# A change to a kernel

A Trainium2 kernel in raw Bass. Each change is traced through the code before it is run; then its result is given, and at the end why.

## The inputs

From the reference program:

~~~python
kernel_name = 'mk_audio_tower_d1_tok_audfeat512_r4_2a58a2'
~~~

The reference program's inputs, by name, type and shape:

~~~text
x: float32 [128, 750, 32]
L0_tok_W: float32 [512, 128]
L0_tok_b: float32 [128]
L0_attn_Wq: float32 [8, 128, 64]
L0_attn_Wk: float32 [8, 128, 64]
L0_attn_Wv: float32 [8, 128, 128]
L0_attn_Wlt: float32 [1024, 128]
L0_ffn_Wr: float32 [128, 8]
L0_ffn_br: float32 [8]
L0_ffn_W1: float32 [8, 128, 512]
L0_ffn_b1: float32 [8, 512]
L0_ffn_W2: float32 [8, 512, 128]
L0_ffn_b2: float32 [8, 128]
~~~

## The kernel

This version passes the check below. Parts that the changes do not touch are left out, as marked.

~~~python
from contextlib import ExitStack
import concourse.bass as bass
from concourse import mybir
ALU = mybir.AluOpType
ACT = mybir.ActivationFunctionType
F32 = mybir.dt.float32
F32R = mybir.dt.float32r
I32 = mybir.dt.int32
AX_X = mybir.AxisListType.X
P = 128
B, L, FEAT = 128, 750, 32
PATCH, STRIDE = 16, 8
S = (L - PATCH) // STRIDE + 1
D = 128
H, E = 8, 64
NE, FF = 8, 512
FC = FF // P
EPS = 1e-5
T = B * S
ROW = STRIDE * FEAT
NROW = S + 1
KC = ROW // P
GB = 4
NG = B // GB
GT = GB * S
HH = H // 2
UN = 2 * GB
LAG_S, LAG_T, LAG_TK, LAG_M, LAG_V = 1, 2, 3, 4, 8
CT = 512
NCH = T // CT
RT = CT // P
NT = T // P
# ... lines 33 to 50 stand in the diff
        return
    eng.wait_ge(sem, value)
# ... lines 53 to 57 left out
def exists(g):
    return not isinstance(g, int) or 0 <= g < NG
def build(nc, x, tok_w, tok_b, wq, wk, wv, wlt, wr, br, w1, b1, w2, b2, out):
# ... lines 61 to 66 stand in the diff
    with ExitStack() as ctx, nc.allow_non_contiguous_dma("biases once"):
        def sb(name, shape, dt=F32, stack=ctx):
            return stack.enter_context(nc.sbuf_tensor(name, shape, dt))
        def sem(name):
# ... lines 71 to 77 stand in the diff
        wlt_l = sb("wlt_l", [P, AC, D], F32R)
        w1_h = sb("w1_h", [D, NE * FF], F32R)
        w1_l = sb("w1_l", [D, NE * FF], F32R)
        loading = ExitStack()
        w2room = sb("w2room", [P, NE, WB], stack=loading)
        loading.close()
# ... lines 84 to 94 left out
        hch0 = sb("hch0", [D, CT])
        first = ExitStack()
        tokw = sb("tokw", [P, 2 * KC, D], stack=first)
# ... lines 98 to 111 left out
        xnT = sb("xnT", [D, 2, GT], stack=first)
        xn_h = sb("xn_h", [D, GT], F32R, stack=first)
        xn_l = sb("xn_l", [D, GT], F32R, stack=first)
        xtok_h = sb("xtok_h", [S, 2, GB, D], F32R, stack=first)
        xtok_l = sb("xtok_l", [S, 2, GB, D], F32R, stack=first)
        z = sb("z", [D, 2, GB, H, S], stack=first)
        peak = sb("peak", [S, 2, HH], stack=first)
        cent = sb("cent", [S, 2, HH, S], stack=first)
        expo = sb("expo", [S, 2, HH, S], stack=first)
        total = sb("total", [S, 2, HH], stack=first)
        inv = sb("inv", [S, 2, HH], stack=first)
        prob = sb("prob", [S, 2, HH, S], stack=first)
        probT_h = sb("probT_h", [S, 2, HH, S], F32R, stack=first)
        probT_l = sb("probT_l", [S, 2, HH, S], F32R, stack=first)
# ... lines 126 to 128 left out
        val = sb("val", [D, 2, GB, HH, S], stack=first)
        w1last_a = w2room[:].rearrange("p e n -> p (e n)")[:, 2 * H * GT:2 * H * GT + NE // 2 * FF]
# ... lines 131 to 136 stand in the diff
        second = ExitStack()
        arow = [arow0, sb("arow1", [P, RT, H * D], stack=second)]
        hch = [hch0, sb("hch1", [D, CT], stack=second)]
        aT_h = sb("aT_h", [P, TURNS, CT], F32R, stack=second)
        aT_l = sb("aT_l", [P, TURNS, CT], F32R, stack=second)
        h1 = sb("h1", [D, 2, CT], stack=second)
        sqB = sb("sqB", [D, CT], stack=second)
        hcB = sb("hcB", [D, CT], stack=second)
        varB = sb("varB", [P, RT], stack=second)
        rstdB = sb("rstdB", [P, 2, RT], stack=second)
        lg = sb("lg", [P, RT, NE], stack=second)
        eq = sb("eq", [P, RT, NE], stack=second)
        key = sb("key", [P, RT, NE], stack=second)
        one1 = sb("one1", [P, RT, NE], stack=second)
        one2 = sb("one2", [P, RT, NE], stack=second)
        mask = sb("mask", [P, RT, NE], F32R, stack=second)
        place = sb("place", [P, RT, NE], stack=second)
        top = sb("top", [P, 8, RT], stack=second)
        base = sb("base", [P, NE], stack=second)
        posf = sb("posf", [P, 2, RT], stack=second)
# ... lines 157 to 164 stand in the diff
        holds = sb("holds", [P, NE], stack=second)
        jump = sb("jump", [P, NE], stack=second)
        tile_no = sb("tile_no", [TILES, 1], stack=second)
        past = sb("past", [TILES, NE], stack=second)
        jumps = sb("jumps", [TILES, NE], stack=second)
        ahead = sb("ahead", [TILES, 1], stack=second)
        entry = sb("entry", [TILES, 2], stack=second)
        second.close()
        third = ExitStack()
        tin = sb("tin", [P, XRING, TR, ROWW], stack=third)
# ... lines 175 to 177 left out
        x_h = sb("x_h", [D, 2, TT], F32R, stack=third)
        x_l = sb("x_l", [D, 2, TT], F32R, stack=third)
        hid_h = sb("hid_h", [P, FC, TT], F32R, stack=third)
        hid_l = sb("hid_l", [P, FC, TT], F32R, stack=third)
# ... lines 182 to 187 stand in the diff
        count_ps, hc_ps = bank[5], bank[6]
        var_ps = count_ps[:, 192:192 + RT]
        cum_ps, ntile_ps, row_ps = res_ps[:, 0:NE], res_ps[:, 64:64 + NE], hc_ps[0:1, 0:2 * TILES]
        xt_ps, hid_ps, y_ps, yt_ps = bank[0], bank[1:5], bank[5:7], bank[7]
        ws_small, ws_tok, ws_qk, ws_v, ws_lt, ws_1, ws_2 = (sem(n) for n in (
            "ws_small", "ws_tok", "ws_qk", "ws_v", "ws_lt", "ws_1", "ws_2"))
        cs = sem("cs")
        qkT_done, qkT_kept, pair_done, pair_kept = (sem(n) for n in ("qkT_done", "qkT_kept", "pair_done", "pair_kept"))
        split_v, split_lt, high_kept, low_kept, split_c = (sem(n) for n in (
            "split_v", "split_lt", "high_kept", "low_kept", "split_c"))
        ws_b1, ws_last, w1_based, ws_b2 = (sem(n) for n in ("ws_b1", "ws_last", "w1_based", "ws_b2"))
        x_in = [sem("x_in0"), sem("x_in1")]
        xT_done, xT_kept, h_done, h_kept, h_out = (sem(n) for n in ("xT_done", "xT_kept", "h_done", "h_kept", "h_out"))
        hc_done, sq_kept, hcs_kept, var_done, var_kept, rstd_kept, diag_kept, spread_done = (sem(n) for n in (
            "hc_done", "sq_kept", "hcs_kept", "var_done", "var_kept", "rstd_kept", "diag_kept", "spread_done"))
        xnT_kept, xnh_kept, xnl_kept, xn_done, xtokh_kept, xtokl_kept = (sem(n) for n in (
            "xnT_kept", "xnh_kept", "xnl_kept", "xn_done", "xtokh_kept", "xtokl_kept"))
        z_done, z_kept = sem("z_done"), sem("z_kept")
        score_done, peak_kept, cent_kept, exp_kept, total_kept, inv_kept = (sem(n) for n in (
            "score_done", "peak_kept", "cent_kept", "exp_kept", "total_kept", "inv_kept"))
        prob_kept, probT_done, probTh_kept, probTl_kept = (sem(n) for n in (
            "prob_kept", "probT_done", "probTh_kept", "probTl_kept"))
        mix_done, mixh_kept, mixl_kept, val_done, val_kept = (sem(n) for n in (
            "mix_done", "mixh_kept", "mixl_kept", "val_done", "val_kept"))
        val_out = [sem("val_out0"), sem("val_out1")]
        a_in = [sem("a_in0"), sem("a_in1")]
        aT_done, aTh_kept, aTl_kept, proj_done, h1_kept = (sem(n) for n in (
            "aT_done", "aTh_kept", "aTl_kept", "proj_done", "h1_kept"))
        hc2_done, sq2_kept, hcs2_kept, var2_done, var2_kept, rstd2_kept = (sem(n) for n in (
            "hc2_done", "sq2_kept", "hcs2_kept", "var2_done", "var2_kept", "rstd2_kept"))
        lg_done, route, mask_kept, gap_kept, gapexp_kept, count_done, posi_kept = (sem(n) for n in (
            "lg_done", "route", "mask_kept", "gap_kept", "gapexp_kept", "count_done", "posi_kept"))
        tok_done, trow_kept, res_done, res_kept, goal_kept = (sem(n) for n in (
            "tok_done", "trow_kept", "res_done", "res_kept", "goal_kept"))
# ... lines 222 to 234 stand in the diff
        block = ctx.enter_context(nc.Block())
        mm = nc.tensor.matmul
        def three(dst, wh, wl, vh, vl, start, stop):
            mm(dst, wh, vh, start=start, stop=False)
            mm(dst, wh, vl, start=False, stop=False)
            return mm(dst, wl, vh, start=False, stop=stop)
# ... lines 241 to 262 left out
        def blocks(eng, total, size, step):
            for n in range(size):
                step(n, 0, n)
            with eng.Fori(1, total // size) as i:
                for q in range(size):
                    step(size * i + q, i, q)
            for n in range(total // size * size, total):
                step(n, n // size, n % size)
        def tiles(eng, step):
            for n in range(XRING):
                step(n, 0, n)
            with eng.Fori(1, (TILES - 2) // XRING) as i:
                for q in range(XRING):
                    step(XRING * i + q, i, q)
            for n in range((TILES - 2) // XRING * XRING, TILES + 1):
                step(n, n // XRING, n % XRING)
        def is_tile(n):
            return not isinstance(n, int) or 0 <= n < TILES
# ... lines 281 to 284 left out
        def lay_pads(eng, experts):
            eng.wait_ge(padi_kept, 1)
# ... lines 287 to 293 stand in the diff
        def first_part_over(eng):
            eng.wait_ge(h_out, 16 * NG)
            for half in (0, 1):
                eng.wait_ge(val_out[half], 16 * NG)
        @block.sync
        def _(sp):
            def load_x(g, i, q):
                at_least(sp, xT_done, KC * (g - 1))
                if isinstance(g, int):
                    src = x_rows[g * GB:(g + 1) * GB, 0:NROW * ROW]
                else:
                    src = x_rows[bass.ds(g * GB, GB), 0:NROW * ROW]
                sp.dma_start(xin[:, q], src.rearrange("b (r c) -> r b c", c=ROW)).then_inc(x_in[q], 16)
            def store_h(g):
                at_least(sp, h_kept, g + 1)
                dst = h_dram[:, g * GT:(g + 1) * GT] if isinstance(g, int) else h_dram[:, bass.ds(g * GT, GT)]
                sp.dma_start(dst, hT[:]).then_inc(h_out, 16)
            def load_a(c, i, q):
                at_least(sp, aT_done, AC * (c - 1))
                at_least(sp, h1_kept, c - 1)
                if isinstance(c, int):
# ... lines 315 to 321 stand in the diff
            sp.dma_start(wv_raw, wv.rearrange("h d f -> d h f")).then_inc(ws_v, 16)
            load_x(1, 0, 1)
            store_h(0)
            def step(g, k, i, q):
# ... lines 326 to 330 left out
                if isinstance(g, int) and g == NG - 1 and k == 0:
                    sp.wait_ge(low_kept, NE)
                    for half in (0, 1):
                        sp.wait_ge(val_out[half], 16 * (CT // GT + 1))
                    load_a(0, 0, 0)
                gv, h = back(g, k, LAG_V)
                if h % HH == HH - 1 and exists(gv):
                    half = h // HH
                    at_least(sp, val_kept, H * gv + h + 1)
                    dst = ax_in[gv * GB:(gv + 1) * GB] if isinstance(gv, int) else ax_in[bass.ds(gv * GB, GB)]
                    sp.dma_start(dst[:, :, half * HH:(half + 1) * HH, :].rearrange("b f h i -> f b (h i)"),
                                 val[:, half].rearrange("f b h i -> f b (h i)")).then_inc(val_out[half], 16)
            steps_first(sp, step)
# ... lines 344 to 357 stand in the diff
                at_least(sp, hid_done, FC * (n - 1))
                for half, src in ((0, w1_h), (1, w1_l)):
                    sp.dma_start(w1t[:, q % 2, half].bitcast(F32),
                                 src[:, bass.ds(e * FF, FF)].bitcast(F32)).then_inc(w1_in[q % 2], 16)
            def load_w2(n, q):
                e = sp.value_load(whosei[0:1, bass.ds(n, 1)], min_val=0, max_val=NE - 1)
                at_least(sp, part_done, FC * (n - 1))
                sp.dma_start(w2t[:, q % 2].bitcast(F32), w2s[:].rearrange("p e n -> p (e n)")[:, bass.ds(e * WB, WB)].bitcast(F32)
# ... lines 366 to 374 stand in the diff
            sp.wait_ge(h1_kept, NCH)
            sp.wait_ge(low_kept, 2 * NE)
            sp.wait_ge(ws_b2, 16)
            lay_pads(sp, range(0, NE, 2))
            sp.wait_ge(table, 1)
# ... lines 380 to 402 stand in the diff
            def const(ins):
                count[0] += 1
# ... lines 405 to 407 left out
            const(pool.memset(average[:], 1.0 / D))
# ... lines 409 to 413 left out
            const(pool.affine_select(out=ident[:], in_=ident[:], compare_op=ALU.not_equal, fill=1.0, base=0,
                                     pattern=[[-1, P]], channel_multiplier=1))
            const(pool.affine_select(out=center[:], in_=center[:], compare_op=ALU.not_equal, fill=1.0 - 1.0 / D,
                                     base=0, pattern=[[-1, P]], channel_multiplier=1))
            const(pool.affine_select(out=before[:], in_=before[:], compare_op=ALU.is_gt, fill=0.0, base=0,
                                     pattern=[[1, P]], channel_multiplier=-1))
# ... lines 420 to 425 left out
            def scale_prob(g, k):
# ... lines 427 to 430 left out
                nc.gpsimd.tensor_tensor(prob[:, k % 2], expo[:, k % 2],
                                        inv[:, k % 2].unsqueeze(2).to_broadcast([S, HH, S]), ALU.mult).then_inc(prob_kept, 1)
            def root(g):
                at_least(pool, var_kept, g + 1)
                at_least(pool, diag_kept, g)
                nc.gpsimd.tensor_tensor(rstdA[:], varA[:], power[0:S, :], ALU.pow).then_inc(rstd_kept, 1)
# ... lines 437 to 442 left out
            def step(g, k, i, q):
# ... lines 444 to 459 left out
                if isinstance(g, int) and g == 1:
# ... lines 461 to 463 left out
                    at = slice(k * FF, (k + 1) * FF)
# ... lines 465 to 475 left out
            def lay(ins):
                laid[0] += 1
                ins.then_inc(goal_kept, 1)
                pool.wait_ge(goal_kept, laid[0])
            lay(pool.iota(base[:], pattern=[[ROOM, NE]], base=0, channel_multiplier=0,
# ... lines 481 to 487 stand in the diff
            lay(pool.iota(tile_no[:], pattern=[[0, 1]], base=0, channel_multiplier=1,
                          allow_small_or_imprecise_dtypes=True))
# ... lines 490 to 500 stand in the diff
                at_least(pool, mask_kept, c - 1)
                nc.gpsimd.tensor_tensor(rstdB[:, q], varB[:], power[:], ALU.pow).then_inc(rstd2_kept, 1)
            def set_goals(c, q):
                pool_waits((scattered[q], 16 * 2 * RT * (c // 2) if isinstance(c, int) else 8 * 2 * RT * (c - q)))
                nc.gpsimd.tensor_copy(trow[:, q, :, :, D:D + 1].bitcast(I32), goal[:].unsqueeze(3)).then_inc(goal_kept, 1)
                pool_waits((goal_kept, LAID + 2 * c + 1))
                nc.gpsimd.tensor_scalar(goal[:], goal[:], float(CT), None, ALU.add).then_inc(goal_kept, 1)
            def scatter(c, q, choice):
                if choice == 0:
                    pool_waits((goal_kept, LAID + 2 * c + 2), (trow_kept, c + 1), (posi_kept, c + 1))
                for r in range(RT):
                    pool.indirect_dma_start(
                        out=sorted_dram, out_offset=bass.IndirectOffsetOnAxis(ap=posi[:, q, choice, r:r + 1], axis=0),
                        in_=trow[:, q, choice, r], in_offset=None).then_inc(scattered[q], 16)
            def chunk(c, i, q, more):
                after_first = not isinstance(c, int) or c > 0
                root2(c, q)
                if after_first:
                    for choice in (0, 1):
                        scatter(c - 1, 1 - q, choice)
                set_goals(c, q)
                if isinstance(c, int) and c in (1, 2):
                    for e in range(4 * c - 4, 4 * c):
                        low_w(w2raw[:, e, :, 1], w2split[:, e, :, 0], w2split[:, e, :, 1], NE + e)
# ... lines 525 to 545 stand in the diff
            act.dma_start(tokb[:], tok_b.rearrange("(d o) -> d o", o=1)).then_inc(ws_small, 16)
            act.dma_start(raw[:, 0:H * E], wq.rearrange("h d e -> d h e")).then_inc(ws_qk, 16)
# ... lines 548 to 552 left out
            def keep_xT(g, c):
                at_least(act, xT_done, KC * g + c + 1)
                at_least(act, h_done, g)
                A(xT[:, c], front_ps[c][:, 0:GB * NROW].rearrange("p (b r) -> p b r", b=GB), ACT.Copy).then_inc(xT_kept, 1)
            def keep_h(g):
# ... lines 558 to 560 left out
                A(hT[:], front_ps[0][:, 0:GT], ACT.Identity, bias=tokb[:]).then_inc(h_kept, 1)
            def keep_sq(g):
                at_least(act, hc_done, g + 1)
                at_least(act, var_done, g)
                A(sqA[:], front_ps[1][:, 0:GT], ACT.Square).then_inc(sq_kept, 1)
            def keep_hc(g):
                at_least(act, xnT_kept, g)
                A(hcA[:], front_ps[1][:, 0:GT], ACT.Copy).then_inc(hcs_kept, 1)
            def keep_xnh(g, q):
# ... lines 570 to 572 left out
                A(xn_h[:], xnT[:, q], ACT.Copy).then_inc(xnh_kept, 1)
            def keep_xtokh(g, q):
                at_least(act, xn_done, g + 1)
                at_least(act, mix_done, UN * (g - 1))
                A(xtok_h[:, q], front_ps[1][0:S, :].rearrange("t (b d) -> t b d", b=GB), ACT.Copy).then_inc(xtokh_kept, 1)
            def keep_z(g, h, q):
                at_least(act, z_done, H * g + h + 1)
                at_least(act, score_done, UN * (g - 1))
                A(z[:, q, :, h, :], front_ps[h % 2][:, 0:GT].rearrange("d (b j) -> d b j", b=GB),
                  ACT.Copy).then_inc(z_kept, 1)
# ... lines 583 to 592 left out
            def step(g, k, i, q):
                more = exists(g + 1)
                gt, kt = back(g, k, LAG_TK)
                if exists(gt):
# ... lines 597 to 599 left out
                    A(probT_h[:, kt % 2], probT_ps[kt % 2][0:S, 0:GT].rearrange("j (h i) -> j h i", h=HH),
                      ACT.Copy).then_inc(probTh_kept, 1)
# ... lines 602 to 608 left out
                def exponentials():
                    if exists(g):
# ... lines 611 to 613 left out
                        A(expo[:, k % 2], cent[:, k % 2], ACT.Exp, scale=1.0 / E).then_inc(exp_kept, 1)
                def keep_mix():
                    gm, km = back(g, k, LAG_M)
                    if exists(gm):
                        n = UN * gm + km
                        half, b = km // GB, km % GB
                        at_least(act, mix_done, n + 1)
                        at_least(act, val_done, H * gm + HH * half - HH)
                        A(mix_h[:, half * HH:(half + 1) * HH, b, :],
                          mix_ps[:, 0:GT].rearrange("d (h i) -> d h i", h=HH), ACT.Copy).then_inc(mixh_kept, 1)
# ... lines 624 to 634 left out
                if exists(gv):
                    a = H * gv + h
                    half = h // HH
# ... lines 638 to 640 left out
                    A(val[:, half, :, h % HH, :], val_ps[:, 0:GT].rearrange("f (b i) -> f b i", b=GB),
                      ACT.Copy).then_inc(val_kept, 1)
# ... lines 643 to 650 left out
                if isinstance(g, int) and g == 1:
                    act.wait_ge(w1_based, k + 1)
                    A(w1_h[:, k * FF:(k + 1) * FF], raw[:, k * FF:(k + 1) * FF], ACT.Copy).then_inc(high_kept, 1)
            steps_first(act, step)
            first_part_computed(act)
            def keep_aTh(c, j):
# ... lines 657 to 659 left out
                A(aT_h[:, j % TURNS], turn_ps[j % TURNS][:], ACT.Copy).then_inc(aTh_kept, 1)
            def keep_sq2(c):
                at_least(act, hc2_done, c + 1)
                at_least(act, var2_done, c)
                A(sqB[:], hc_ps[:], ACT.Square).then_inc(sq2_kept, 1)
                at_least(act, tok_done, c)
                A(hcB[:], hc_ps[:], ACT.Copy).then_inc(hcs2_kept, 1)
            def keep_trow(c, q):
                at_least(act, tok_done, c + 1)
                at_least(act, rstd2_kept, c + 1)
                at_least(act, scattered[q], 16 * 2 * RT * (c // 2) if isinstance(c, int) else 8 * 2 * RT * (c - q))
                act.wait_ge(goal_kept, SETUP)
                for r in range(RT):
# ... lines 673 to 682 stand in the diff
            for j in range(AC):
                keep_aTh(0, j)
            def chunk(c, i, q, more):
                for j in range(AC):
                    if more:
                        keep_aTh(c + 1, j)
# ... lines 689 to 695 stand in the diff
                    if isinstance(c, int) and c in (1, 2) and j >= AC - 4:
                        act.wait_ge(ws_2, 16 * NE)
                        e = 4 * c + j - AC
                        A(w2split[:, e, :, 0], w2raw[:, e, :, 1], ACT.Copy).then_inc(high_kept, 1)
            steps_second(act, chunk)
            lay_pads(act, range(1, NE, 2))
            def keep_x(n, q):
                at_least(act, xt_done, n + 1)
                at_least(act, hid_done, FC * (n - 1))
                A(x_h[:, q % 2], xt_ps[:], ACT.Copy).then_inc(xh_kept, 1)
            def keep_hid(n, f):
                at_least(act, hid_done, FC * n + f + 1)
                at_least(act, part_done, FC * (n - 1) + f + 1)
                A(hid_h[:, f], hid_ps[f][:], ACT.Relu).then_inc(hidh_kept, 1)
            def keep_yT(m, b):
                at_least(act, part_done, FC * (m + 1))
                at_least(act, yt_done, m - 1)
                A(yT[:, b], y_ps[b][:], ACT.Identity, bias=b2t[:, b:b + 1]).then_inc(yT_kept, 1)
            keep_x(0, 0)
            def tile(n, i, q):
# ... lines 716 to 722 left out
                if is_tile(n + 1):
                    keep_x(n + 1, q + 1)
# ... lines 725 to 730 stand in the diff
            dve.wait_ge(cs, 9)
            for j in range(4):
# ... lines 733 to 741 left out
            def keep_var(g):
                at_least(dve, var_done, g + 1)
                at_least(dve, rstd_kept, g)
                V.tensor_scalar(varA[:], front_ps[0][0:S, 0:GB], EPS, None, ALU.add).then_inc(var_kept, 1)
            def keep_diag(g):
                at_least(dve, rstd_kept, g + 1)
                at_least(dve, spread_done, g)
                V.tensor_tensor(diag[:], ident[0:S, 0:S].unsqueeze(1).to_broadcast([S, GB, S]),
                                rstdA[:].unsqueeze(2).to_broadcast([S, GB, S]), ALU.mult).then_inc(diag_kept, 1)
# ... lines 751 to 781 left out
            def step(g, k, i, q):
                gs, ks = back(g, k, LAG_S)
                if exists(gs):
                    n = UN * gs + ks
                    at_least(dve, exp_kept, n + 1)
                    V.tensor_reduce(total[:, ks % 2], expo[:, ks % 2], AX_X, ALU.add).then_inc(total_kept, 1)
# ... lines 788 to 816 left out
                if exists(gm):
                    n = UN * gm + km
                    half, b = km // GB, km % GB
                    at_least(dve, mixh_kept, n + 1)
                    V.tensor_tensor(mix_l[:, half * HH:(half + 1) * HH, b, :],
                                    mix_ps[:, 0:GT].rearrange("d (h i) -> d h i", h=HH),
                                    mix_h[:, half * HH:(half + 1) * HH, b, :].bitcast(F32),
# ... lines 824 to 827 left out
                if isinstance(g, int) and g == 0:
# ... lines 829 to 836 left out
            def keep_h1(c, i, q):
                at_least(dve, proj_done, AC * (c + 1))
                if isinstance(c, int):
                    dve.wait_ge(a_in[q], 32 * (c // 2 + 1))
# ... lines 841 to 847 stand in the diff
                V.tensor_scalar(varB[:], var_ps, EPS, None, ALU.add).then_inc(var2_kept, 1)
            step_no = [0]
# ... lines 850 to 854 left out
            def take_logits(c, q):
# ... lines 856 to 860 left out
                link(c, V.tensor_tensor(lg[:], lg[:], brs[:].unsqueeze(1).to_broadcast([P, RT, NE]), ALU.add))
# ... lines 862 to 872 left out
            def chosen(c):
                at_least(dve, count_done, c)
                V.tensor_tensor(mask[:], one1[:], one2[:], ALU.add).then_inc(mask_kept, 1)
# ... lines 876 to 881 left out
            def rows_of(c, q):
                at_least(dve, count_done, c + 1)
                dve.wait_ge(goal_kept, SETUP)
# ... lines 885 to 924 left out
            weigh(NCH - 1)
            rows_of(NCH - 1, (NCH - 1) % 2)
            done = [0]
            def then(ins):
                done[0] += 1
                ins.then_inc(route, 1)
                dve.wait_ge(route, NR * NCH + done[0])
            V.tensor_copy(padi[:], base[0:1, :]).then_inc(padi_kept, 1)
            then(V.tensor_tensor(held[:], base[:], ebase[:], ALU.subtract))
            V.tensor_scalar(holds[0:MOST], held[0:MOST], starts[0:MOST, 0:1], None, ALU.is_gt).then_inc(holds_kept, 1)
            dve.wait_ge(counted, 1)
            then(V.tensor_tensor(past[:], tile_no[:].to_broadcast([TILES, NE]), cum_ps[0:TILES], ALU.is_ge))
            then(V.tensor_scalar(jump[:], ntile_ps, -float(TT), float(ROOM), ALU.mult, ALU.add))
            then(V.tensor_reduce(ahead[:], past[:], AX_X, ALU.add))
            then(V.tensor_scalar(entry[:, 0:1], ahead[:], float(NE - 1), None, ALU.min))
# ... lines 940 to 946 stand in the diff
            def low_x(n, q):
                at_least(dve, xh_kept, n + 1)
                V.tensor_tensor(x_l[:, q % 2], xt_ps[:], x_h[:, q % 2].bitcast(F32), ALU.subtract).then_inc(xl_kept, 1)
            def low_hid(n, f):
                at_least(dve, hidh_kept, FC * n + f + 1)
                V.scalar_tensor_tensor(hid_l[:, f], hid_ps[f][:], 0.0, hid_h[:, f].bitcast(F32),
# ... lines 953 to 959 stand in the diff
            def tile(n, i, q):
                if is_tile(n):
# ... lines 962 to 965 left out
                if is_tile(n):
                    low_hid(n, 3)
# ... lines 968 to 973 stand in the diff
            def turn_x(g, c, i, q):
                at_least(pe, z_kept, H * g - 1 + c)
# ... lines 976 to 981 left out
            def embed(g):
                n = 0
                for c in range(KC):
                    at_least(pe, xT_kept, KC * g + c + 1)
                    for late in (0, 1):
                        ins = mm(front_ps[0][:, 0:GT], tokw[:, late * KC + c], xT[:, c, :, late:late + S],
# ... lines 988 to 998 left out
            def spread(g):
                at_least(pe, diag_kept, g + 1)
                mm(front_ps[0][:, 0:GT], ones[0:S, :], diag[:], start=True, stop=True).then_inc(spread_done, 1)
# ... lines 1002 to 1041 left out
            def step(g, k, i, q):
                more = exists(g + 1)
                if exists(g):
                    n = UN * g + k
                    half, b = k // GB, k % GB
# ... lines 1047 to 1097 left out
            def turn_a(c, j, q):
                m = AC * c + j
                if j == 0:
                    if isinstance(c, int):
                        pe.wait_ge(a_in[q], 32 * (c // 2 + 1))
                    else:
                        pe.wait_ge(a_in[q], 16 * (c - q + 2))
# ... lines 1105 to 1116 left out
            def centre2(c, q):
                at_least(pe, h1_kept, c + 1)
                at_least(pe, hcs2_kept, c)
                mm(hc_ps[:], center[:], h1[:, q], start=True, stop=True).then_inc(hc2_done, 1)
# ... lines 1121 to 1178 left out
            pe.wait_ge(trow_kept, NCH)
# ... lines 1180 to 1182 left out
            pe.wait_ge(entries_kept, 1)
# ... lines 1184 to 1187 left out
            pe.wait_ge(table, 1)
            pe.wait_ge(posi_kept, NCH)
            pe.wait_ge(trow_kept, NCH)
            pe.wait_ge(res_kept, NCH)
# ... lines 1192 to 1213 left out
            def turn_y(m, b):
# ... lines 1215 to 1218 left out
                ins.then_inc(yt_done, 1)
# ... lines 1220 to 1244 left out
def kernel(**inputs):
# ... lines 1246 to 1250 left out
    arrays, args = {}, []
    for name in _INS:
# ... lines 1253 to 1259 stand in the diff
~~~

## The check

Each version is built for the chip and then run in the instruction-level simulator with its race detector on. The run must end, and the outputs must be finite and agree with the reference within bounds. A version can fail by a data race, a semaphore race, a deadlock, NaN or inf, wrong values, a read of memory that it has not written, or a refusal by the build. The simulator fills memory that was never written with NaN and refuses most reads of bytes that still belong to an earlier tile.

## Change 1, to the kernel above

~~~diff
--- before.py
+++ after.py
@@ -33,18 +33,21 @@
 TURNS = 4
 LAG_P = 2
 AC = H * D // P
-ROWW = D + 4
+ROWW = D + 2
 TT = 512
 TR = TT // P
 ROOM = T + TT
 TILES = 2 * T // TT + NE - 1
 SPARE_ROW = NE * ROOM
-SORTED_ROWS = SPARE_ROW + TT
-OUT_ROWS = T + TT
+SPARE = NE - 1
+SORTED_ROWS = SPARE_ROW + SPARE * TT
+CEIL = -(-SPARE * TR * ROWW // D)
+Y_ROWS = 2 * T + (NE + SPARE) * TT
+FIN = 4
 MOST = T // TT
 XRING = 4
 WB = FC * 2 * D
-SETUP = 9
+SETUP = 11
 assert 2 * T % TT == 0 and T % CT == 0 and GT <= 512 and HH * S == GT and H * S * D == S * H * D
 def at_least(eng, sem, value):
     if isinstance(value, int) and value <= 0:
@@ -61,6 +64,7 @@
     ax_dram = nc.dram_tensor("ax_scratch", (T * H * D,), F32, kind="Internal").ap()
     h_dram = nc.dram_tensor("h_scratch", (D, T), F32, kind="Internal").ap()
     sorted_dram = nc.dram_tensor("sorted_scratch", (SORTED_ROWS, ROWW), F32, kind="Internal").ap()
+    y_dram = nc.dram_tensor("y_scratch", (Y_ROWS, D), F32, kind="Internal").ap()
     ax_in = ax_dram.rearrange("(b f h i) -> b f h i", f=D, h=H, i=S)
     ax_rows = ax_dram.rearrange("(t c) -> t c", c=H * D)
     x_rows = x.rearrange("b l f -> b (l f)")
@@ -71,7 +75,7 @@
             return ctx.enter_context(nc.semaphore(name))
         ident = sb("ident", [P, P])
         center = sb("center", [P, P])
-        average = sb("average", [P, P])
+        average = sb("average", [P, 1])
         ones = sb("ones", [P, P])
         before = sb("before", [P, P])
         wlt_h = sb("wlt_h", [P, AC, D], F32R)
@@ -131,6 +135,7 @@
         w1last = (w1last_a, w1last_b[:])
         wv_raw = val[:].rearrange("d a b h i -> d (a b h i)")[:, 0:H * D].rearrange("d (h f) -> d h f", h=H)
         first.close()
+        h1tok = sb("h1tok", [P, NT, D])
         padi = sb("padi", [1, NE], I32)
         whosei = sb("whosei", [1, TILES], I32)
         wherei = sb("wherei", [1, TILES], I32)
@@ -157,8 +162,9 @@
         posi = sb("posi", [P, 2, 2, RT], I32, stack=second)
         goal = sb("goal", [P, 2, RT], stack=second)
         trow = sb("trow", [P, 2, 2, RT, ROWW], stack=second)
-        res = sb("res", [P, 2, RT, D], stack=second)
-        blank = sb("blank", [P, TR, ROWW], stack=second)
+        blank = sb("blank", [P, NE, TR, ROWW], stack=second)
+        spare_rows = h1tok[:, NT - CEIL:NT].rearrange("p n d -> p (n d)")[:, 0:SPARE * TR * ROWW].rearrange(
+            "p (k r w) -> p k r w", k=SPARE, r=TR)
         ebase = sb("ebase", [P, NE], stack=second)
         held = sb("held", [P, NE], stack=second)
         starts = sb("starts", [P, 1], stack=second)
@@ -182,6 +188,10 @@
         yT = sb("yT", [D, 2, TT], stack=third)
         ytok = sb("ytok", [P, 2, TR, D], stack=third)
         third.close()
+        fourth = ExitStack()
+        yin = sb("yin", [P, FIN, 2, RT, D], stack=fourth)
+        osb = sb("osb", [P, FIN, RT, D], stack=fourth)
+        fourth.close()
         bank = [ctx.enter_context(nc.psum_tensor(f"bank{i}", [P, 512], F32)) for i in range(8)]
         front_ps, score_ps, probT_ps, mix_ps, val_ps = bank[0:2], bank[2:4], bank[4:6], bank[6], bank[7]
         turn_ps, proj_ps, tok_ps, res_ps = (bank[0], bank[1], bank[4], bank[7]), bank[2], bank[3], bank[3]
@@ -222,13 +232,16 @@
         scattered = [sem("scattered0"), sem("scattered1")]
         passed, counted, entries_kept, listed = (sem(n) for n in ("passed", "counted", "entries_kept", "listed"))
         padi_kept, holds_kept = sem("padi_kept"), sem("holds_kept")
-        table, pads_in, spares_in, dump_in = (sem(n) for n in ("table", "pads_in", "spares_in", "dump_in"))
-        res_out = [sem("res_out0"), sem("res_out1")]
+        table, pads_in, spares_in = (sem(n) for n in ("table", "pads_in", "spares_in"))
         tile_in = [sem(f"tile_in{i}") for i in range(XRING)]
         w1_in, w2_in = ([sem(f"{n}{i}") for i in (0, 1)] for n in ("w1_in", "w2_in"))
         xt_done, xh_kept, xl_kept = (sem(n) for n in ("xt_done", "xh_kept", "xl_kept"))
         hid_done, hidh_kept, hidl_kept, part_done = (sem(n) for n in ("hid_done", "hidh_kept", "hidl_kept", "part_done"))
-        yT_kept, yt_done, ytok_kept, added = (sem(n) for n in ("yT_kept", "yt_done", "ytok_kept", "added"))
+        yT_kept, yt_done, ytok_kept = (sem(n) for n in ("yT_kept", "yt_done", "ytok_kept"))
+        y_out = [sem("y_out0"), sem("y_out1")]
+        y_in = [sem(f"y_in{i}") for i in range(FIN)]
+        sum1_kept, sum2_kept = sem("sum1_kept"), sem("sum2_kept")
+        out_sent = [sem(f"out_sent{i}") for i in range(FIN)]
         Z_FIRST = {5: (1,), 6: (3,), 7: (6,)}
         Z_THEN = {4: (0,), 5: (2,), 6: (4, 5), 7: (7,)}
         NR = 22
@@ -287,7 +300,7 @@
             for e in experts:
                 row = eng.value_load(padi[0:1, e:e + 1], min_val=e * ROOM, max_val=e * ROOM + T)
                 eng.dma_start(sorted_dram[bass.ds(row, TT), :].rearrange("(p r) w -> p r w", p=P),
-                              blank[:]).then_inc(pads_in, 16)
+                              blank[:, e]).then_inc(pads_in, 16)
         def first_part_computed(eng):
             eng.wait_ge(h_out, 16 * NG)
             eng.wait_ge(val_kept, H * NG)
@@ -315,7 +328,7 @@
                     rows, cols = ax_rows[c * CT:(c + 1) * CT, :], h_dram[:, c * CT:(c + 1) * CT]
                 else:
                     rows, cols = ax_rows[bass.ds(c * CT, CT), :], h_dram[:, bass.ds(c * CT, CT)]
-                sp.dma_start(arow[q][:], rows.rearrange("(r p) n -> p r n", p=P)).then_inc(a_in[q], 16)
+                sp.dma_start(arow[q][:], rows.rearrange("(p r) n -> p r n", p=P)).then_inc(a_in[q], 16)
                 sp.dma_start(hch[q][:], cols).then_inc(a_in[q], 16)
             load_x(0, 0, 0)
             sp.dma_start(tokw[:], tok_w.rearrange("(c p) d -> p c d", p=P)).then_inc(ws_tok, 16)
@@ -344,14 +357,9 @@
             first_part_computed(sp)
             load_a(1, 0, 1)
             first_part_over(sp)
-            def store_res(c, q):
-                at_least(sp, res_kept, c + 1)
-                sl = slice(c * CT, (c + 1) * CT) if isinstance(c, int) else bass.ds(c * CT, CT)
-                sp.dma_start(out[sl, :].rearrange("(r p) d -> p r d", p=P), res[:, q]).then_inc(res_out[q], 16)
             def chunk(c, i, q, more):
                 if not isinstance(c, int) or c + 2 < NCH:
                     load_a(c + 2, i + 1, q)
-                store_res(c, q)
             steps_second(sp, chunk)
             def load_w1(n, q):
                 e = sp.value_load(whosei[0:1, bass.ds(n, 1)], min_val=0, max_val=NE - 1)
@@ -366,9 +374,9 @@
                              ).then_inc(w2_in[q % 2], 16)
                 at_least(sp, yT_kept, n - 1)
                 sp.dma_start(b2t[:, q % 2:q % 2 + 1], b2T[:, bass.ds(e, 1)]).then_inc(w2_in[q % 2], 16)
-            def load_tile(n, q):
+            def load_tile(n, i, q):
                 row = sp.value_load(wherei[0:1, bass.ds(n, 1)], min_val=0, max_val=SORTED_ROWS - TT)
-                at_least(sp, added, 16 * TR * (n - XRING + 1))
+                at_least(sp, y_out[q % 2], 16 * TR * (2 * i + q // 2 - 1))
                 sp.dma_start(tin[:, q], sorted_dram[bass.ds(row, TT), :].rearrange("(p r) w -> p r w", p=P)
                              ).then_inc(tile_in[q], 16)
             sp.wait_ge(proj_done, AC * NCH)
@@ -380,23 +388,31 @@
             for n in (0, 1):
                 load_w1(n, n)
                 load_w2(n, n)
-            for half in (0, 1):
-                sp.wait_ge(res_out[half], 16 * ((NCH + 1 - half) // 2))
             sp.wait_ge(pads_in, 16 * NE)
-            sp.wait_ge(spares_in, 16)
+            sp.wait_ge(spares_in, 16 * SPARE)
             for half in (0, 1):
                 sp.wait_ge(scattered[half], 16 * 2 * RT * ((NCH + 1 - half) // 2))
-            load_tile(0, 0)
-            load_tile(1, 1)
+            load_tile(0, 0, 0)
+            load_tile(1, 0, 1)
             def tile(n, i, q):
                 if not isinstance(n, int) or n + 2 < TILES:
-                    load_tile(n + 2, (q + 2) % XRING)
+                    load_tile(n + 2, i + (q + 2) // XRING, (q + 2) % XRING)
                 if not isinstance(n, int) or 2 <= n + 1 < TILES:
                     load_w2(n + 1, q + 1)
                 if not isinstance(n, int) or n + 2 < TILES:
                     load_w1(n + 2, q)
             tiles(sp, tile)
-            sp.wait_ge(added, 16 * TR * TILES)
+            for half in (0, 1):
+                sp.wait_ge(y_out[half], 16 * TR * ((TILES + 1 - half) // 2))
+            def rows(ap, c, first):
+                sl = slice(first + c * CT, first + (c + 1) * CT) if isinstance(c, int) else bass.ds(c * CT + first, CT)
+                return ap[sl, :].rearrange("(p r) d -> p r d", p=P)
+            def load_y(c, i, q):
+                at_least(sp, sum2_kept, c - FIN + 1)
+                for choice in (0, 1):
+                    sp.dma_start(yin[:, q, choice], rows(y_dram, c, (1 - choice) * T)).then_inc(y_in[q], 16)
+            blocks(sp, NCH, FIN, load_y)
+            sp.wait_ge(sum2_kept, NCH)
         @block.gpsimd
         def _(pool):
             count = [0]
@@ -481,7 +497,7 @@
                           allow_small_or_imprecise_dtypes=True))
             lay(pool.iota(ebase[:], pattern=[[ROOM, NE]], base=0, channel_multiplier=0,
                           allow_small_or_imprecise_dtypes=True))
-            lay(pool.iota(goal[:], pattern=[[0, 2], [P, RT]], base=0, channel_multiplier=1,
+            lay(pool.iota(goal[:], pattern=[[-T, 2], [1, RT]], base=T, channel_multiplier=RT,
                           allow_small_or_imprecise_dtypes=True))
             lay(pool.iota(starts[:], pattern=[[0, 1]], base=0, channel_multiplier=TT,
                           allow_small_or_imprecise_dtypes=True))
@@ -490,11 +506,17 @@
             lay(pool.memset(trow[:, :, :, :, D:ROWW], 0.0))
             lay(pool.memset(trow[:, :, :, :, D - 1:D], 1.0))
             lay(pool.memset(blank[:], 0.0))
-            lay(pool.iota(blank[:, :, D:D + 1].bitcast(I32), pattern=[[1, TR]], base=T, channel_multiplier=TR))
+            lay(pool.memset(spare_rows, 0.0))
+            lay(pool.iota(blank[:, :, :, D:D + 1].bitcast(I32), pattern=[[TT, NE], [1, TR]], base=2 * T,
+                          channel_multiplier=TR))
+            lay(pool.iota(spare_rows[:, :, :, D:D + 1].bitcast(I32), pattern=[[TT, SPARE], [1, TR]], base=2 * T + NE * TT,
+                          channel_multiplier=TR))
             LAID = laid[0]
             assert LAID == SETUP
-            pool.dma_start(sorted_dram[SPARE_ROW:SPARE_ROW + TT, :].rearrange("(p r) w -> p r w", p=P), blank[:]).then_inc(spares_in, 16)
-            pool.dma_start(out[T:T + TT, :].rearrange("(p r) d -> p r d", p=P), blank[:, :, 0:D]).then_inc(dump_in, 16)
+            for k in range(SPARE):
+                row = SPARE_ROW + k * TT
+                pool.dma_start(sorted_dram[row:row + TT, :].rearrange("(p r) w -> p r w", p=P),
+                               spare_rows[:, k]).then_inc(spares_in, 16)
             def root2(c, q):
                 at_least(pool, var2_kept, c + 1)
                 at_least(pool, trow_kept, c - 1)
@@ -525,21 +547,21 @@
             steps_second(pool, chunk)
             for choice in (0, 1):
                 scatter(NCH - 1, (NCH - 1) % 2, choice)
-            for half in (0, 1):
-                pool.wait_ge(res_out[half], 16 * ((NCH + 1 - half) // 2))
-            pool.wait_ge(dump_in, 16)
             def tile(n, i, q):
                 m = n - 1
                 if is_tile(m):
                     b = (q - 1) % XRING
                     pool_waits((tile_in[b], 16 * ((m // XRING if isinstance(m, int) else i - int(q == 0)) + 1)),
-                               (ytok_kept, m + 1),
-                               (added, 16 * TR * m))
+                               (ytok_kept, m + 1))
                     for r in range(TR):
                         pool.indirect_dma_start(
-                            out=out, out_offset=bass.IndirectOffsetOnAxis(ap=tin[:, b, r, D:D + 1].bitcast(I32), axis=0),
-                            in_=ytok[:, b % 2, r], in_offset=None, compute_op=ALU.add).then_inc(added, 16)
+                            out=y_dram, out_offset=bass.IndirectOffsetOnAxis(ap=tin[:, b, r, D:D + 1].bitcast(I32), axis=0),
+                            in_=ytok[:, b % 2, r], in_offset=None).then_inc(y_out[b % 2], 16)
             tiles(pool, tile)
+            def add_second(c, i, q):
+                at_least(pool, sum1_kept, c + 1)
+                nc.gpsimd.tensor_tensor(osb[:, q], osb[:, q], yin[:, q, 1], ALU.add).then_inc(sum2_kept, 1)
+            blocks(pool, NCH, FIN, add_second)
         @block.scalar
         def _(act):
             A = nc.scalar.activation
@@ -673,10 +695,12 @@
                     ins = A(trow[:, q, :, r, 0:D - 1], tok_ps[:, r * D:(r + 1) * D - 1].unsqueeze(1).to_broadcast([P, 2, D - 1]),
                             ACT.Copy, scale=rstdB[:, q, r:r + 1])
                 ins.then_inc(trow_kept, 1)
-            def keep_res(c, q):
+            def keep_res(c):
                 at_least(act, res_done, c + 1)
-                at_least(act, res_out[q], 16 * (c // 2) if isinstance(c, int) else 8 * (c - q))
-                A(res[:, q], res_ps[:].rearrange("p (r d) -> p r d", r=RT), ACT.Copy).then_inc(res_kept, 1)
+                if isinstance(c, int) and c == 1:
+                    act.wait_ge(spares_in, 16 * SPARE)
+                dst = h1tok[:, c * RT:(c + 1) * RT] if isinstance(c, int) else h1tok[:, bass.ds(c * RT, RT)]
+                A(dst, res_ps[:].rearrange("p (r d) -> p r d", r=RT), ACT.Copy).then_inc(res_kept, 1)
             def keep_gapexp(c):
                 at_least(act, gap_kept, c + 1)
                 A(top[:, 3], top[:, 2], ACT.Exp).then_inc(gapexp_kept, 1)
@@ -689,7 +713,7 @@
                     if j == 1:
                         keep_sq2(c)
                     if j == 3:
-                        keep_res(c, q)
+                        keep_res(c)
                     if j == AC - 1:
                         keep_trow(c, q)
                         keep_gapexp(c)
@@ -725,6 +749,13 @@
                 if is_tile(n):
                     keep_hid(n, 3)
             tiles(act, tile)
+            def send(c, i, q):
+                at_least(act, sum2_kept, c + 1)
+                sl = slice(c * CT, (c + 1) * CT) if isinstance(c, int) else bass.ds(c * CT, CT)
+                act.dma_start(out[sl, :].rearrange("(p r) d -> p r d", p=P), osb[:, q]).then_inc(out_sent[q], 16)
+            blocks(act, NCH, FIN, send)
+            for q in range(FIN):
+                act.wait_ge(out_sent[q], 16 * ((NCH - q + FIN - 1) // FIN))
         @block.vector
         def _(dve):
             V = nc.vector
@@ -841,7 +872,8 @@
                 else:
                     dve.wait_ge(a_in[q], 16 * (c - q + 2))
                 at_least(dve, res_done, c - 1)
-                V.tensor_tensor(h1[:, q], proj_ps[:], hch[q][:], ALU.add).then_inc(h1_kept, 1)
+                V.tensor_tensor(h1[:, q].rearrange("d (r p) -> d r p", r=RT), proj_ps[:].rearrange("d (r p) -> d r p", r=RT),
+                                hch[q][:].rearrange("d (p r) -> d r p", r=RT), ALU.add).then_inc(h1_kept, 1)
             def keep_var2(c):
                 at_least(dve, var2_done, c + 1)
                 at_least(dve, rstd2_kept, c)
@@ -940,7 +972,7 @@
             then(V.tensor_tensor(jumps[:], past[:], jump[0:TILES], ALU.mult))
             then(V.tensor_reduce(ahead[:], jumps[:], AX_X, ALU.add))
             then(V.scalar_tensor_tensor(ahead[:], tile_no[:], float(TT), ahead[:], ALU.mult, ALU.add))
-            V.tensor_scalar(entry[:, 1:2], ahead[:], float(SPARE_ROW), None, ALU.min).then_inc(entries_kept, 1)
+            V.tensor_copy(entry[:, 1:2], ahead[:]).then_inc(entries_kept, 1)
             dve.wait_ge(listed, 1)
             then(V.tensor_copy(whosei[:], row_ps[:, 0:TILES]))
             V.tensor_copy(wherei[:], row_ps[:, TILES:2 * TILES]).then_inc(table, 1)
@@ -953,7 +985,10 @@
                                        ALU.max, ALU.subtract).then_inc(hidl_kept, 1)
             def weigh_y(m, b):
                 at_least(dve, yt_done, m + 1)
-                at_least(dve, added, 16 * TR * (m - 1))
+                if isinstance(m, int):
+                    at_least(dve, y_out[b % 2], 16 * TR * (m // 2))
+                else:
+                    dve.wait_ge(y_out[b % 2], 8 * TR * (m - b % 2))
                 V.tensor_tensor(ytok[:, b % 2], yt_ps[:].rearrange("p (r d) -> p r d", r=TR),
                                 tin[:, b, :, D + 1:D + 2].to_broadcast([P, TR, D]), ALU.mult).then_inc(ytok_kept, 1)
             low_x(0, 0)
@@ -968,6 +1003,13 @@
                 if is_tile(n - 1):
                     weigh_y(n - 1, (q - 1) % XRING)
             tiles(dve, tile)
+            def add_first(c, i, q):
+                at_least(dve, y_in[q], 32 * (i + 1))
+                at_least(dve, out_sent[q], 16 * i)
+                res = h1tok[:, c * RT:(c + 1) * RT] if isinstance(c, int) else h1tok[:, bass.ds(c * RT, RT)]
+                V.tensor_tensor(osb[:, q], yin[:, q, 0], res, ALU.add).then_inc(sum1_kept, 1)
+            dve.wait_ge(res_kept, NCH)
+            blocks(dve, NCH, FIN, add_first)
         @block.tensor
         def _(pe):
             pe.wait_ge(cs, 9)
@@ -1253,7 +1295,7 @@
         a = _np.ascontiguousarray(inputs[name])
         arrays[f"in_{name}_dram"] = a
         args.append(nc.dram_tensor(f"in_{name}_dram", a.shape, _mybir.dt.from_np(a.dtype), kind="ExternalInput").ap())
-    args.append(nc.dram_tensor("out_0_dram", (OUT_ROWS, D), F32, kind="ExternalOutput").ap())
+    args.append(nc.dram_tensor("out_0_dram", (T, D), F32, kind="ExternalOutput").ap())
     build(nc, *args)
     r = _run(nc, [arrays], core_ids=[0])
-    return r.results[0]["out_0_dram"][:T].reshape(B, S, D)
+    return r.results[0]["out_0_dram"].reshape(B, S, D)
~~~

### Trace

1. The diff in order, with B=128, S=92, T=11776, NCH=23, RT=TR=4, NT=92, TILES=53:
 - Constants: ROWW 132→130; SPARE=7; CEIL=ceil(3640/128)=29; Y_ROWS=2T+15·512; SETUP 9→11.
 - `y_dram` added; `average` becomes [P,1]; `h1tok` (47104 B/partition) is placed between `first` and `second`.
 - `res` removed; `blank` is per expert; `spare_rows` is a view of h1tok's tail.
 - `yin` and `osb` sit in a `fourth` stack.
 - Semaphores: `added`, `res_out`, `dump_in` removed; `y_out`, `y_in`, `sum1_kept`, `sum2_kept`, `out_sent` added.
 - Token order in a chunk becomes (p r): arow, h1, goal, out.
 - Pool scatters plainly into y_dram; a closing loop loads, adds twice and sends.
 - `keep_res` writes h1tok; the entry clamp is removed; the output has T rows.

2. Token order. arow row p·4+r sits at partition p, block r, so transposed columns run (r p). The new add views `hch` as `"d (p r) -> d r p"` and the others as `"d (r p) -> d r p"`: column r·128+p meets token 4p+r. The goal iota gives T−T·choice+r+4p, the same token. Only `proj_ps` is a PSUM input, so the operand rule of the Trainium skill's PSUM page holds. The send uses `"(p r) d -> p r d"`. Consistent.

3. Do two scatters hit one y row? Choice 0 owns T..2T−1 and choice 1 owns 0..T−1. Pads of expert e own 2T+512e..+511, spares 2T+8·512+512k..+511; the largest index is 31231 and Y_ROWS is 31232. Each expert's pad rows appear in its last tile only. Destinations are unique, so dropping the `added` chain loses no accumulation. Rows 0..2T−1 are each written once before `load_y`, which reads choice 0 from T and choice 1 from 0. Closed.

4. Unclamped entry. For a spare tile every `past` is 1: row = 8·ROOM − 512·total + 512n = SPARE_ROW+512(n−total). Since 23552/512=46, total≥46 and n−total≤6. That equals `max_val=SORTED_ROWS - TT`, and seven spare blocks are stored. Closed.

5. Setup count. Nine old `lay` calls plus one memset and one iota give 11. Every `lay` waits before the next, so the iota over zeroed bytes is ordered. `spares_in` gets 7·16, and both waits ask 112. The spare view covers h1tok blocks 63..91; `keep_res` first touches 63 at c=15. The wait at c==1 on Activation precedes it, and the existing `c in (1, 2)` tests show these trips are Python integers. That closes the reuse.

6. Tile-ring waits. Loading n=4i+q overwrites tile n−4; same-parity tiles through n−4 number 2i+q//2−1, as written: n=4 asks 64, n=6 asks 128, n=52 (i=13) asks 1600=25·64. Could tile n−2's increments fill the count? `weigh_y` of that tile first waits for all m//2 earlier same-parity tiles, and its scatter waits on `ytok_kept`, so no. In the Fori form 8·4·(m−b%2) is the same number: m=5 gives 128. The final waits are 27·64 and 26·64, matching 27 even and 26 odd tiles.

7. Closing loop. `blocks` peels 0..3, runs i=1..4 for 4..19, then 20..22.
 - `y_in[q]` rises 32 per chunk; DVE waits 32(i+1); the next loads into q wait `sum2_kept >= c-3`, after both readers of yin.
 - DVE waits `out_sent[q] >= 16*i` before rewriting osb; Pool follows sum1, Activation follows sum2.
 - The last waits are 6,6,6,5 sends, matching 23 chunks.
 - `yin` and `osb` lie over `third`. The complete y_out counts imply every tile's matmuls, tin reads and ytok reads are over. Closed.

8. `third` over `second`. Larger `blank` moves offsets: roughly trow 44–52 KB, blank 52–69 KB, against hid, yT and ytok below 58 KB. Those are written only after a tile arrives, and `load_tile` waits for `pads_in`, all spares and all scatters. The early w1t and w2t loads fall over arow1 and aT, finished under `proj_done` and `h1_kept`. Closed.

9. `average` with one column. Variance outputs have GB or RT columns, one per block, which fits squares as the stationary operand and one moving column; the matmuls are left out. The memset fills all that is left.

10. Register-addressed h1tok. `h1tok[:, bass.ds(c * RT, RT)]` is an SBUF operand starting in a register on Activation and DVE. The SBUF page of the Trainium skill treats register-held starts as existing; here all are multiples of 2048 B. The reader waits `res_kept >= 23`. Closed.

11. Space. Printed `second` objects total about 69412 B; h1tok, padi, whosei and wherei 47560; ident, center, ones, before, average, wlt, w1 and hch0 about 45060. The split w2 adds 32768, and arow0, if separate, 16384: about 211184 of the skill's roughly 212992. Lines 84–94 hold further small constants, so the exact total cannot be formed. The 508 B cut from `average` is consistent with a tight fit.

12. New overlaps with `first`. `second` now begins 47560 B higher. Do its buffers reach `val` while `val_out` still reads it? `first_part_computed` covers h_out and val_kept only, and Activation relies on it. aT_h, aT_l, h1, sqB, hcB and varB end near offset 90.6 KB. Printed `first` objects before val give about 54.5 KB; lines 98–111 and 126–128 add xin, xT, hT, diag, weights and perhaps mix. If these exceed some 36 KB, val lies above those early writes; if not, h1 or hcB could touch it. The deciding sizes are left out. trow and blank reach higher still, but follow Pool's setup, whose wait is in lines 465–475, unseen. h1tok itself ends at 47104, below val. This remains an open possibility, not a finding.

13. Removed waits. Pool no longer waits `res_out` or `dump_in`; nothing now accumulates into `out`. Old out stores are gone, so each out row is written once, by Activation's queue. `keep_res` loses the buffer wait because every chunk has its own h1tok rows. Closed.

14. Weighing. Values, indices, ring counts and final drains all agree. The riskiest access is the store of spare rows inside h1tok, closed by `act.wait_ge(spares_in, 16 * SPARE)`. What remains is the unseen layout: a race with val_out first, lack of space second. Neither follows from printed lines, so the forecast is a pass with moderate confidence.

Verdict before the run: it passes the check (chance of passing: 68 in 100).

### Result

The version passed the check. It also gave the right result on a Trainium2 chip.

## Why change 1 passed

A near version failed with a data race:

~~~text
RaceCondition: Single-core race (core 0)
WRITE(y_scratch) without proper synchronization with prior op WRITE(y_scratch) that updates y_out0 to 1664, but this WRITE only waited on y_out0 >= 1600. Both are SDMA packets (numbered per (queue, engine) ring, over the whole run, in the order their producers registered them): prior is packet #401 on SWDGE queue 0 (qPoolDynamic) engine 10; current is packet #402 on SWDGE queue 0 (qPoolDynamic) engine 0: different SDMA engines of one queue, and nothing but a waited semaphore orders packets across engines. Remedy: wait the earlier DMA's semaphore before issuing the later one, or keep every pack [cut]
[cut]
~~~

From that version to this one (the hunks that bear on the fault; 4 others are left out):

~~~diff
--- before.py
+++ after.py
@@ -40,11 +40,13 @@
 TILES = 2 * T // TT + NE - 1
 SPARE_ROW = NE * ROOM
-SORTED_ROWS = SPARE_ROW + TT
-Y_ROWS = 2 * T + TT
+SPARE = NE - 1
+SORTED_ROWS = SPARE_ROW + SPARE * TT
+CEIL = -(-SPARE * TR * ROWW // D)
+Y_ROWS = 2 * T + (NE + SPARE) * TT
 FIN = 4
 MOST = T // TT
 XRING = 4
 WB = FC * 2 * D
-SETUP = 9
+SETUP = 11
 assert 2 * T % TT == 0 and T % CT == 0 and GT <= 512 and HH * S == GT and H * S * D == S * H * D
 def at_least(eng, sem, value):
@@ -161,5 +163,7 @@
         goal = sb("goal", [P, 2, RT], stack=second)
         trow = sb("trow", [P, 2, 2, RT, ROWW], stack=second)
-        blank = sb("blank", [P, TR, ROWW], stack=second)
+        blank = sb("blank", [P, NE, TR, ROWW], stack=second)
+        spare_rows = h1tok[:, NT - CEIL:NT].rearrange("p n d -> p (n d)")[:, 0:SPARE * TR * ROWW].rearrange(
+            "p (k r w) -> p k r w", k=SPARE, r=TR)
         ebase = sb("ebase", [P, NE], stack=second)
         held = sb("held", [P, NE], stack=second)
@@ -297,5 +301,5 @@
                 row = eng.value_load(padi[0:1, e:e + 1], min_val=e * ROOM, max_val=e * ROOM + T)
                 eng.dma_start(sorted_dram[bass.ds(row, TT), :].rearrange("(p r) w -> p r w", p=P),
-                              blank[:]).then_inc(pads_in, 16)
+                              blank[:, e]).then_inc(pads_in, 16)
         def first_part_computed(eng):
             eng.wait_ge(h_out, 16 * NG)
@@ -503,8 +507,15 @@
             lay(pool.memset(trow[:, :, :, :, D - 1:D], 1.0))
             lay(pool.memset(blank[:], 0.0))
-            lay(pool.iota(blank[:, :, D:D + 1].bitcast(I32), pattern=[[1, TR]], base=2 * T, channel_multiplier=TR))
+            lay(pool.memset(spare_rows, 0.0))
+            lay(pool.iota(blank[:, :, :, D:D + 1].bitcast(I32), pattern=[[TT, NE], [1, TR]], base=2 * T,
+                          channel_multiplier=TR))
+            lay(pool.iota(spare_rows[:, :, :, D:D + 1].bitcast(I32), pattern=[[TT, SPARE], [1, TR]], base=2 * T + NE * TT,
+                          channel_multiplier=TR))
             LAID = laid[0]
             assert LAID == SETUP
-            pool.dma_start(sorted_dram[SPARE_ROW:SPARE_ROW + TT, :].rearrange("(p r) w -> p r w", p=P), blank[:]).then_inc(spares_in, 16)
+            for k in range(SPARE):
+                row = SPARE_ROW + k * TT
+                pool.dma_start(sorted_dram[row:row + TT, :].rearrange("(p r) w -> p r w", p=P),
+                               spare_rows[:, k]).then_inc(spares_in, 16)
             def root2(c, q):
                 at_least(pool, var2_kept, c + 1)
@@ -960,5 +973,5 @@
             then(V.tensor_reduce(ahead[:], jumps[:], AX_X, ALU.add))
             then(V.scalar_tensor_tensor(ahead[:], tile_no[:], float(TT), ahead[:], ALU.mult, ALU.add))
-            V.tensor_scalar(entry[:, 1:2], ahead[:], float(SPARE_ROW), None, ALU.min).then_inc(entries_kept, 1)
+            V.tensor_copy(entry[:, 1:2], ahead[:]).then_inc(entries_kept, 1)
             dve.wait_ge(listed, 1)
             then(V.tensor_copy(whosei[:], row_ps[:, 0:TILES]))
~~~

The place most likely to break is the plain scatter into `y_dram`: consecutive tiles go out unordered, since the change drops `(added, 16 * TR * m)`, which had serialised them. It holds because no two tiles name the same row. Rows 0 to 2T−1 are the two choices; pads get `pattern=[[TT, NE], [1, TR]], base=2 * T`; the seven spare blocks get `base=2 * T + NE * TT`. `Y_ROWS` covers all 31232 rows.

The near version had `Y_ROWS = 2 * T + TT` and one `blank` for every expert and for the spare. Its `ALU.min` with `SPARE_ROW` also sent every spare tile to that single block, so pad rows of several tiles hit rows 2T to 2T+511. In the message the prior write brings `y_out0` to 1664 = 26·64, the last scatter of tile 50. The current one knows only 1600, what tile 50's `weigh_y` waits for; likely it is tile 51, which counts on `y_out1`.

The rule is in the message and in the Trainium skill's DMA page: a shared queue does not order DMAs across engines; the earlier one's completion has to be waited for before the later one is issued. Whether the near version harms a chip is not shown; the shared rows are never read by `load_y`.

The trace in hindsight. Step 3 decided it: "Destinations are unique" answers exactly the hazard the near version hit, and step 4 supplies the seven distinct spare blocks. Step 14 named the spare store inside `h1tok` as riskiest; the near run shows the row destinations were. One figure is off: in step 12, 47560 B is the distance from the start of `first` to `second`; `padi`, `whosei` and `wherei` already stood there, so the change raises `second` over `first` by `h1tok`'s 47104 B. The offsets drawn from it, such as 90.6 KB, stand.

Recounted: top row 31231, 27 and 26 tiles, 211184 B, 54496 B before `val`. Steps 9, 11 and 12 rested on left-out lines, and part of step 5 on inferring that trips 1 and 2 are Python integers. The build settles the space doubt. The simulator pass settles the `val` overlap for that run only; the chip's right result shows no harm in its run.

To carry over. When an accumulating scatter chained by a semaphore becomes unchained plain scatters, check that every row of every tile, padding and spare tiles included, has its own destination, or that a wait orders the writers.
